# Linear attention, causal attention and two passes of expert-gated attention

A Trainium2 kernel in raw Bass, and a series of changes to it. Each change is traced through the code, then its result is given.

The kernel runs four stages on one core: linear attention, a switch stage with top-two expert gates per head, causal attention, and the switch stage again, all on a residual kept in `x_res`. The Tensor engine fills eight PSUM banks `B[0]` to `B[7]`, the Scalar engine takes exponentials and high halves, Pool takes low halves, and Vector reduces maxima, builds `gates` and accumulates the gated experts. A switch stage runs 33 iterations through `over_iterations`, each of 16 `kt` steps that interleave attention of one block with row maxima of the next, queries of the one after and output units of the one before. Expert weights arrive in 16 chunks through four `stage` slots. All order between engines comes from hand-written semaphore counts, and so does order within one engine where queue order is not enough.

## The inputs

The reference program's inputs, by name, type and shape:

~~~text
L0_attn_a_x: float32 [1, 2048, 128]
L0_attn_a_Wq: float32 [128, 128]
L0_attn_a_bq: float32 [128]
L0_attn_a_Wk: float32 [128, 128]
L0_attn_a_bk: float32 [128]
L0_attn_a_Wv: float32 [128, 128]
L0_attn_a_bv: float32 [128]
L0_attn_a_Wo: float32 [128, 128]
L0_attn_a_bo: float32 [128]
L0_attn_b_g_ln: float32 [128]
L0_attn_b_Wq: float32 [128, 128]
L0_attn_b_Wkv: float32 [128, 256]
L0_attn_b_Wo: float32 [128, 128]
L0_ffn_q_w: float32 [1024, 128]
L0_ffn_k_w: float32 [1024, 128]
L0_ffn_v_w: float32 [64, 128, 128]
L0_ffn_o_w: float32 [64, 128, 128]
L0_ffn_sel_v_w: float32 [64, 128]
L0_ffn_sel_o_w: float32 [64, 128]
L0_ffn_route_scale: float32 [1]
~~~

## The kernel

This version passes the check below. Parts that the changes do not touch are left out, as marked.

~~~python
from contextlib import ExitStack
import math
import concourse.bass as bass
from concourse import mybir
F32 = mybir.dt.float32
F16 = mybir.dt.float16
BF16 = mybir.dt.bfloat16
ALU = mybir.AluOpType
ACT = mybir.ActivationFunctionType
AX = mybir.AxisListType
P = 128
T = 2048
NT = T // P
BLK = 512
NB = T // BLK
TPB = BLK // P
EPS = 1e-5
HA = 16
DA = P // HA
SCALE_A = DA ** -0.5
ROWS = 32
GROUPS = P // ROWS
HF = 8
EX = 8
SCALE_F = P ** -0.5
QUADS = HF * EX // 4
G_X = 64.0
G_W = 1024.0
G_Y = 128.0
G_C = 256.0
G_S = G_X * G_Y
ONE_K = 2048.0
G_M = G_S / ONE_K
SLOTS_C = 5
AHEAD_C = 4
LOG_P = 8 * math.log(2.0)
def hybrid_program(nc, x_in, Wq, bq, Wk, bk, Wv, bv, Wo, bo, g_ln, Wbq, Wbkv, Wbo,
                   q_w, k_w, v_w, o_w, sel_v_w, sel_o_w, route_scale, out):
    with ExitStack() as ctx:
        def sem(name):
            return ctx.enter_context(nc.semaphore(name))
        def sb(name, shape, dt=F32, stack=ctx):
            return stack.enter_context(nc.sbuf_tensor(name, shape, dt))
# ... lines 44 to 71 left out
            def sa(name, shape, dt=F32):
                return sb(name, shape, dt, a)
# ... lines 74 to 95 left out
            def sf(name, shape, dt=F32):
                return sb(name, shape, dt, a)
# ... lines 98 to 124 left out
            def sc(name, shape, dt=F32):
                return sb(name, shape, dt, a)
# ... lines 127 to 142 left out
        B = [ctx.enter_context(nc.psum_tensor(f"bank{i}", [P, BLK], F32)) for i in range(8)]
        ds = bass.ds
        def quarter(i):
            return i >> 2 if isinstance(i, int) else (i >> 2).with_bounds(min_val=i.min_val >> 2, max_val=i.max_val >> 2)
# ... lines 147 to 171 left out
        def top_half(x):
            return x.bitcast(BF16)[:, 1::2]
        def norm_vector(v, k, src, dst):
# ... lines 175 to 183 left out
            v.wait_ge(s["root"], k + 1)
            v.reciprocal(lnv[:, 2, :], lnv[:, 1, :]).then_inc(s["chain"], 1)
            v.wait_ge(s["chain"], 5 * k + 1)
            v.tensor_tensor(lnv[:, 3, :], lnv[:, 2, :], lnv[:, 2, :], ALU.mult).then_inc(s["chain"], 1)
            v.wait_ge(s["chain"], 5 * k + 2)
            v.tensor_tensor(lnv[:, 4, :], lnv[:, 3, :], lnv[:, 0, :], ALU.mult).then_inc(s["chain"], 1)
            v.wait_ge(s["chain"], 5 * k + 3)
            v.tensor_scalar(lnv[:, 3, :], lnv[:, 4, :], -0.5, 1.5, ALU.mult, ALU.add).then_inc(s["chain"], 1)
            v.wait_ge(s["chain"], 5 * k + 4)
            v.tensor_tensor(lnv[:, 5, :], lnv[:, 3, :], lnv[:, 2, :], ALU.mult).then_inc(s["chain"], 1)
            v.wait_ge(s["chain"], 5 * k + 5)
            for t in range(NT):
                v.tensor_scalar(dst[:, t, :], src[:, t, :], mv[:, t, 0:1], lnv[:, 5, t:t + 1],
# ... lines 197 to 200 left out
        def linear_tensor(pe):
# ... lines 202 to 214 left out
            for g in range(2):
                pe.wait_ge(qk_cen, 2 * HF // 2 * (g + 1))
                for h in range(HF // 2):
                    hh = g * HF // 2 + h
# ... lines 219 to 277 left out
        def linear_scalar(a):
# ... lines 279 to 300 left out
            for n in range(NT // 2):
                ps = B[2 + n % 2][:, :].rearrange("p (r a c) -> p r a c", r=2, a=2)
                a.wait_ge(s["k_ps"], n + 1)
                if n >= 2:
                    a.wait_ge(s["k"], n - 1)
                a.activation(k_exp[:, n % 2, :, :], ps[:, :, 0, :], ACT.Exp).then_inc(s["k_exp"], 1)
                a.activation(k_pos[:, n % 2, :, :], ps[:, :, 0, :], ACT.Relu).then_inc(s["k_pos"], 1)
                a.activation(v_nat[:, 2 * n:2 * n + 2, 0:P], ps[:, :, 1, :], ACT.Copy).then_inc(s["v"], 1)
            experts_scalar(a, 0, 3)
            for b in range(NB):
                a.wait_ge(s["at_ps"], b + 1)
                a.activation(aT[:, b * BLK:(b + 1) * BLK], B[4 + b % 2][:, :], ACT.Copy).then_inc(s["at"], 1)
            experts_scalar(a, 3, 8)
        def linear_vector(v):
            s = a_s
            v.memset(v_nat[:, :, P:P + 1], 1.0).then_inc(vconst, 1)
            v.wait_ge(ld_x, 16)
            norm_vector(v, 0, x_res, xn)
            v.wait_ge(ld_qk, 32)
            v.tensor_copy(cen[:, :, :], qk_w[:, :, :, 0]).then_inc(s["cen"], 1)
            v.wait_ge(s["cen"], 1)
            for h in range(HF):
                for w in range(2):
                    v.tensor_scalar(qk_w[:, w, h, :], qk_w[:, w, h, :], cen[:, w, h:h + 1], None,
# ... lines 325 to 359 left out
                    ins = v.tensor_tensor(
                        a_nat[:, b % 2, 2 * n:2 * n + 2, :].rearrange("p t (h c) -> p t h c", c=DA),
                        nd[n][:, :, 0:P].rearrange("p t (h c) -> p t h c", c=DA),
                        r.broadcast_to([P, 2, HA, DA]), ALU.mult)
                ins.then_inc(s["an"], 1)
            for b in range(NB):
                v.wait_ge(s["y_ps"], b + 1)
                xr = x_res[:, b * TPB:(b + 1) * TPB, :].rearrange("p a b -> p (a b)")
                v.tensor_tensor(xr, B[6 + b % 2][:, :], xr, ALU.add).then_inc(s["res"], 1)
        def expert_parts(n):
            h = n // 2
            return (x[:, h * EX:(h + 1) * EX, :].rearrange("p a b -> p (a b)")
                    for x in ((vw_hi, vw_lo), (ow_hi, ow_lo))[n % 2])
        def experts_scalar(a, n0, n1):
            for n in range(n0, n1):
                hi, _ = expert_parts(n)
                a.wait_ge(ld_e[n % 4], 16 * (n // 4 + 1))
                a.activation(stage[:, n % 4, :], stage[:, n % 4, :], ACT.Copy, scale=G_W).then_inc(e_up, 1)
                a.wait_ge(e_up, n + 1)
                a.activation(hi, stage[:, n % 4, :], ACT.Copy).then_inc(e_hi, 1)
        def experts_pool(g):
            for n in range(2 * HF):
                hi, lo = expert_parts(n)
                g.wait_ge(e_hi, n + 1)
                g.tensor_tensor(lo, stage[:, n % 4, :], hi, ALU.subtract).then_inc(e_lo, 1)
        def loads(sp):
            sp.dma_start(x_res[:, :, :], x_in.rearrange("b (t p) c -> p (b t) c", p=P)).then_inc(ld_x, 16)
            for w, src in enumerate((Wq, Wk, Wv, Wo)):
                sp.dma_start(w_nat[:, w, :], src).then_inc(ld_w, 16)
            col = lambda x: x.rearrange("(p a) -> p a", a=1)
            row = lambda x: x.rearrange("(a c) -> a c", a=1)
# ... lines 391 to 402 left out
            sp.dma_start(wbo[:, :], Wbo).then_inc(ld_c, 16)
            for n in range(2 * HF):
                src, h = (v_w, o_w)[n % 2], n // 2
                if n >= 4:
                    sp.wait_ge(e_lo, n - 3)
                sp.dma_start(stage[:, n % 4, :].rearrange("p (e c) -> p e c", e=EX),
                             src[h * EX:(h + 1) * EX].rearrange("e p c -> p e c")).then_inc(ld_e[n % 4], 16)
        def constants_pool(g):
            g.memset(ident[:, :], 0.0).then_inc(zeroed, 1)
            g.memset(head_mask[:, :], 1.0).then_inc(zeroed, 1)
            g.wait_ge(zeroed, 1)
            g.affine_select(out=ident[:, :], in_=ident[:, :], compare_op=ALU.not_equal, fill=1.0,
                            base=0, pattern=[[-1, P]], channel_multiplier=1).then_inc(consts, 1)
            g.wait_ge(consts, 1)
            g.tensor_copy(ident16[:, :], ident[:, :]).then_inc(consts, 1)
            g.memset(ones[:, :], 1.0).then_inc(consts, 1)
            hm = head_mask[:, :].rearrange("p (h c) -> p h c", c=DA)
            g.wait_ge(zeroed, 2)
            g.affine_select(out=hm, in_=hm, compare_op=ALU.is_ge, fill=0.0, base=0,
                            pattern=[[-DA, HA], [0, DA]], channel_multiplier=1).then_inc(consts, 1)
            g.wait_ge(consts, 4)
            g.affine_select(out=hm, in_=hm, compare_op=ALU.is_ge, fill=0.0, base=DA - 1,
                            pattern=[[DA, HA], [0, DA]], channel_multiplier=-1).then_inc(consts, 1)
        def causal_constants_pool(g):
            for n, x in enumerate((place[:, :, :, :], hd_mk[:, :, :], dg[:, :, :], big_id[:, :], row_one[:, :])):
                g.memset(x, 0.0).then_inc(zeroed, 1)
            g.wait_ge(zeroed, 7)
            heads = ident16[:, :].rearrange("p (h c) -> p h c", c=DA)
            for kind, part, b in ((0, 0, 0), (0, 0, 1), (0, 1, 2), (1, 0, 0), (1, 1, 1), (1, 0, 2)):
                g.tensor_copy(place[:, kind, part, :].rearrange("p (h r) -> p h r", r=ROWS)
                              [:, :, 1 + b * DA:1 + (b + 1) * DA], heads).then_inc(consts_c, 1)
            g.memset(row_one[0:1, :], ONE_K).then_inc(consts_c, 1)
            g.affine_select(out=hd_mk[:, :, :], in_=hd_mk[:, :, :], base=0, compare_op=ALU.not_equal, fill=1.0,
                            pattern=[[-ROWS, GROUPS], [-1, ROWS]], channel_multiplier=1).then_inc(consts_c, 1)
            g.affine_select(out=big_id[:, :], in_=big_id[:, :], base=0, pattern=[[-1, P]],
                            compare_op=ALU.not_equal, fill=2.0 ** 60, channel_multiplier=1).then_inc(consts_c, 1)
            g.affine_select(out=dg[:, 0, :], in_=dg[:, 0, :], base=0, pattern=[[-1, P]],
                            compare_op=ALU.is_ge, fill=-2.0 ** 60, channel_multiplier=1).then_inc(consts_c, 1)
            g.affine_select(out=dg[:, 1, :], in_=dg[:, 1, :], base=0, pattern=[[1, P]],
                            compare_op=ALU.is_ge, fill=-2.0 ** 60, channel_multiplier=-1).then_inc(consts_c, 1)
        NI = HF * NB
        EXTRA_MX = (5, 7, 11)
        MX_AT = [[] for _ in range(NT)]
        for u in range(NT):
            MX_AT[[k for k in range(13) for _ in range(1 + (k in EXTRA_MX))][u]].append(u)
        MX_BANK = [7 if u in [x[1] for x in MX_AT if len(x) > 1] else 4 for u in range(NT)]
        MX_LAST = [max([w for w in range(u) if MX_BANK[w] == MX_BANK[u]], default=None) for u in range(NT)]
        def first_units():
            steps = []
            for kt in range(NT):
                steps.append([(0, kt + 2, q) for q in range(2) if kt + 2 < NT])
                if kt >= 8:
                    steps[-1].append((1, (kt - 8) // 2, kt % 2))
            return steps
        HEAD_START = [(0, t, q) for t in range(2) for q in range(2)]
        FIRST = first_units()
        FIRST_DONE = [(h, t) for h, t, q in HEAD_START + [u for st in FIRST for u in st] if q == 1]
        def parts(i):
            lo, hi = (i, i) if isinstance(i, int) else (i.min_val, i.max_val)
            return dict(att=hi < NI, mx=hi + 1 < NI, y=hi + 2 < NI, v=hi < NI - NB, o=lo >= 1)
        def f_mx(i):
            return parts(i)["mx"]
        def unit_base(i):
            if isinstance(i, int) and i == 0:
                return 2 * NT
            lo = i if isinstance(i, int) else i.min_val
            if lo < NI - NB:
                return i * 16 + (2 * NT + 8 - 16)
            return i * 8 + (2 * NT + 8 - 16 + 8 * (NI - NB))
        def over_iterations(eng, body):
            body(0)
            for i in range(1, NB):
                body(i)
            with eng.Fori(NB, NI - NB) as i:
                body(i)
            with eng.Fori(NI - NB, NI - 2) as i:
                body(i)
            body(NI - 2)
            body(NI - 1)
            body(NI)
        def switch_tensor(pe, k):
            s = f_s[k]
            def queries(j):
                h, b = quarter(j), j & 3
                xs = [x[:, ds(b * BLK, BLK)] for x in (x_hi, x_lo)]
                pe.matmul(B[7][:, :], m_hi[:, h, :], xs[0], start=True, stop=False)
                pe.matmul(B[7][:, :], m_hi[:, h, :], xs[1], start=False, stop=False)
                pe.matmul(B[7][:, :], m_lo[:, h, :], xs[0], start=False, stop=True).then_inc(s["y_ps"], 1)
            def max_unit(j, u, bank, ready=None):
# ... lines 492 to 494 left out
                if ready is not None:
                    pe.wait_ge(s["mx"], ready)
                pe.matmul(B[bank][:, :], y_hi[:, j & 3, t * P:(t + 1) * P], xk_hi[:, kb * BLK:(kb + 1) * BLK],
                          start=True, stop=True).then_inc(s["mx_ps"], 1)
# ... lines 499 to 535 left out
            def unit(n, par, parts3, w_hi, w_lo, first):
                if not first:
                    pe.wait_ge(s["gated"], n * 4 - 4)
                hi, lo = parts3
# ... lines 540 to 544 left out
            def v_unit(n, par, h, t, q, first=False):
                ts = ds(t * P, P)
                ws = ds(h * EX + 4 * q, 4)
                unit(n, par, (x_hi[:, ts], x_lo[:, ts]), vw_hi[:, ws, :], vw_lo[:, ws, :], first)
            def o_unit(n, par, h, t, q):
                ts = slice(t * P, (t + 1) * P)
                ws = ds(h * EX + 4 * q, 4)
                unit(n, par, (cT[:, 0, ts], cT[:, 1, ts]), ow_hi[:, ws, :], ow_lo[:, ws, :], False)
            def turn_context(i):
                if parts(i)["att"]:
                    pe.wait_ge(s["row"], i + 1)
                pe.wait_ge(s["c_hi"], i)
                pe.wait_ge(s["c_lo"], i)
                turned = B[7][:, :].bitcast(F16)
                for w in range(2):
                    for t in range(TPB):
                        mm = pe.transpose(turned[:, w * BLK + t * P:w * BLK + (t + 1) * P],
                                          c16[:, w, t, :], ident16[:, :])
                mm.then_inc(s["ct_ps"], 1)
            def max_at(i, kt, second):
                if not f_mx(i) or len(MX_AT[kt]) <= second:
                    return
                u = MX_AT[kt][second]
                if u == 0 or MX_BANK[u] == 4:
                    ready = i * 16 + (17 + MX_LAST[u]) if u else i * 16 + 16
                else:
                    f = parts(i)
                    if kt < 8 and f["o"]:
                        pe.wait_ge(s["ct"], i)
                    elif kt > 8 and f["y"]:
                        pe.wait_ge(s["y_lo"], i + 3)
                    ready = None if MX_LAST[u] is None else i * 16 + (17 + MX_LAST[u])
                max_unit(i + 1, u, MX_BANK[u], ready)
            def body(i):
                f = parts(i)
                first = isinstance(i, int) and i == 0
                ub = unit_base(i)
                n0 = len(HEAD_START)
                for kt in range(NT):
                    max_at(i, kt, 0)
                    if first:
                        if kt == 8 and k == 0:
                            pe.wait_ge(e_lo, 2 * HF)
                        for h, t, q in FIRST[kt]:
                            v_unit(n0, n0 % 2, h, t, q)
                            n0 += 1
                    elif f["v"] and kt < 8:
                        v_unit(ub + kt, kt % 2, quarter(i) + 1, (i & 3) * TPB + kt // 2, kt % 2)
                    if f["o"] and kt == 3:
                        turn_context(i)
                    if f["o"] and kt >= 8:
                        if kt == 8:
                            pe.wait_ge(s["ct"], i)
                        j = i - 1
                        m = kt - 8
                        o_unit(ub + (8 if f["v"] else 0) + m, m % 2, quarter(j), m // 2, m % 2)
                    if f["y"] and kt == 8:
                        pe.wait_ge(s["mx"], i * 16 + (17 + MX_AT[7][1]))
                        queries(i + 2)
                    if f["mx"] and kt == 13:
                        pe.wait_ge(s["mx"], i * 16 + 32)
                        shift_rows(i + 1)
                    if f["att"]:
                        context(i, kt)
                        max_at(i, kt, 1)
                        if kt < NT - 2:
                            scores(i, kt + 2)
                        elif f["mx"]:
                            scores(i + 1, kt + 2 - NT)
            pe.wait_ge(ln_s["xn"], NT * (2 + 3 * k))
# ... lines 615 to 626 left out
            pe.wait_ge(s["x_lo"], NB)
            queries(0)
            pe.wait_ge(s["y_lo"], 1)
            queries(1)
            pe.wait_ge(s["xk"], 4)
            for u in range(NT):
                max_unit(0, u, 4 + u % 3, u - 2 if u >= 3 else None)
            pe.wait_ge(s["y_lo"], 2)
            shift_rows(0)
            scores(0, 0)
            scores(0, 1)
            if k == 0:
                pe.wait_ge(e_lo, 1)
            pe.wait_ge(s["mx"], NT)
            for n, (h, t, q) in enumerate(HEAD_START):
                v_unit(n, n % 2, h, t, q, first=n < 2)
# ... lines 643 to 649 left out
        def switch_scalar(a, k):
# ... lines 651 to 657 left out
            for b in range(NB):
                a.wait_ge(s["lg_ps"], b + 1)
                a.activation(gp[:, b * TPB:(b + 1) * TPB, :].rearrange("p a b -> p (a b)"), B[4 + b][:, :],
                             ACT.Sigmoid).then_inc(s["lg"], 1)
            def queries(j):
                a.wait_ge(s["y_ps"], j + 1)
                a.activation(y_hi[:, j & 3, :], B[7][:, :], ACT.Copy,
                             scale=G_Y / (G_X * G_W)).then_inc(s["y_hi"], 1)
            def row(j):
                a.wait_ge(s["sh_ps"], j + 1)
                a.activation(y_hi[0:1, j & 3, :], B[7][0:1, :], ACT.Copy).then_inc(s["row"], 1)
            def exps(j, kt):
                n = j * 16 + kt
                a.wait_ge(s["st_ps"], n + 1)
                early = isinstance(j, int) and j == 0
                if not (early and kt < 4):
                    a.wait_ge(s["pv_ps"], n - 3)
                a.activation(p32[:, kt % 4, :], B[kt % 2][:, :], ACT.Exp,
                             scale=1.0 / G_S).then_inc(s["p"], 1)
            def v_part(h, t, tt, n):
                a.wait_ge(s["vsum"], n + 1)
                a.activation(v_hi[:, h & 1, t, 0:P], v32[:, tt, :], ACT.Copy).then_inc(s["v_hi"], 1)
            def body(i):
                f = parts(i)
                for kt in range(NT):
                    if f["att"] and kt == NT - 1:
                        a.wait_ge(s["pv_ps"], i * 16 + 16)
                        if f["o"]:
                            a.wait_ge(s["c32"], i)
                        for t in range(2):
                            a.activation(c_raw[:, 2 * t:2 * t + 2, :].rearrange("p a b -> p (a b)"),
                                         B[2 + t][:, 0:2 * (P + 1)], ACT.Copy).then_inc(s["c_raw"], 1)
                    if f["mx"] and kt == 13:
                        row(i + 1)
                    if f["att"]:
                        if kt < NT - 2:
                            exps(i, kt + 2)
                        elif f["mx"]:
                            exps(i + 1, kt + 2 - NT)
                    if f["o"] and kt == 1:
                        a.wait_ge(s["c32"], i)
                        a.activation(c16[:, 0, :, :].rearrange("p a b -> p (a b)"),
                                     c32[:, :, :].rearrange("p a b -> p (a b)"), ACT.Copy).then_inc(s["c_hi"], 1)
                    if f["o"] and kt == 4:
                        a.wait_ge(s["ct_ps"], i)
                        a.activation(cT[:, :, :].rearrange("p a b -> p (a b)"),
                                     B[7][:, :].bitcast(F16), ACT.Copy).then_inc(s["ct"], 1)
                    if isinstance(i, int) and i == 0:
                        first_parts(kt, v_part)
                    elif f["v"] and kt in (2, 4, 6, 8):
                        tt = kt // 2 - 1
                        v_part(quarter(i) + 1, (i & 3) * TPB + tt, tt, i * TPB + (NT + tt))
                    if f["y"] and kt == 8:
                        queries(i + 2)
            queries(0)
            queries(1)
            if k == 0:
                experts_scalar(a, 8, 2 * HF)
            row(0)
            exps(0, 0)
            exps(0, 1)
            a.wait_ge(s["ones"], 1)
            for n in range(2):
                v_part(0, n, n, n)
            over_iterations(a, body)
        def switch_pool(g, k):
            s = f_s[k]
            def p_part(j, kt):
                g.wait_ge(s["p"], j * 16 + (kt + 1))
                if not (isinstance(j, int) and j == 0 and kt < 4):
                    g.wait_ge(s["pv_ps"], j * 16 + (kt - 3))
                g.tensor_tensor(p_lo[:, kt % 4, :], p32[:, kt % 4, :], top_half(p32[:, kt % 4, :]),
                                ALU.subtract).then_inc(s["p_lo"], 1)
            def v_part(h, t, tt, n):
                g.wait_ge(s["v_hi"], n + 1)
                g.tensor_tensor(v_lo[:, h & 1, t, :], v32[:, tt, :], v_hi[:, h & 1, t, 0:P],
                                ALU.subtract).then_inc(s["v_lo"], 1)
            def body(i):
                f = parts(i)
                for kt in range(NT):
                    if f["att"]:
                        if kt < NT - 2:
                            p_part(i, kt + 2)
                        elif f["mx"]:
                            p_part(i + 1, kt + 2 - NT)
                    if isinstance(i, int) and i == 0:
                        first_parts(kt, v_part)
                    elif f["v"] and kt in (3, 5, 7, 9):
                        tt = kt // 2 - 1
                        v_part(quarter(i) + 1, (i & 3) * TPB + tt, tt, i * TPB + (NT + tt))
            g.wait_ge(s["xk"], 2)
            g.memset(xk_hi[0:1, :], ONE_K).then_inc(s["xk"], 1)
            g.memset(xk_lo[0:1, :], 0.0).then_inc(s["xk"], 1)
            p_part(0, 0)
            p_part(0, 1)
            for n in range(2):
                v_part(0, n, n, n)
            over_iterations(g, body)
        def switch_vector(v, k):
            s = f_s[k]
            prev = a_s["res"] if k == 0 else c_s["res"]
            v.wait_ge(prev, NB)
            norm_vector(v, 1 + 3 * k, x_res, xn)
# ... lines 761 to 769 left out
            for e in range(EX):
                v.memset(tie[:, e:e + 1], float(EX - e)).then_inc(s["choice"], 1)
            chain = [EX]
            v_gain, o_gain = G_X / (G_X * G_W), 1.0 / (G_C * G_W)
            def queries(j):
                v.wait_ge(s["y_hi"], j + 1)
                v.scalar_tensor_tensor(y_lo[:, j & 3, :], B[7][:, :], G_Y / (G_X * G_W), y_hi[:, j & 3, :],
                                       ALU.mult, ALU.subtract).then_inc(s["y_lo"], 1)
            def max_unit(j, u, bank):
                v.wait_ge(s["mx_ps"], j * 16 + (u + 1))
                v.tensor_reduce(mx[:, u // NB, u % NB:u % NB + 1], B[bank][:, :], AX.X,
                                ALU.max).then_inc(s["mx"], 1)
            def shift_of(j):
                v.wait_ge(s["mx"], j * 16 + 16)
                v.tensor_reduce(negm[:, :], mx[:, :, :], AX.X, ALU.max, negate=True).then_inc(s["negm"], 1)
                v.wait_ge(s["negm"], j + 1)
                v.tensor_scalar(shift[:, :], negm[:, :], G_M / G_S, G_M * LOG_P,
                                ALU.mult, ALU.add).then_inc(s["shift"], 1)
            def choice_step(n, half, h0, h1):
                nh = h1 - h0
                cs = slice(half * 64 + h0 * EX, half * 64 + h1 * EX)
                prob, gate = gp[:, :, cs], gates[:, :, cs]
                four = lambda x: x.rearrange("p t (h e) -> p t h e", e=EX)
                one = lambda n: g1[:, n, 0:NT * nh]
                over = lambda n: one(n).rearrange("p (t h a) -> p t h a", h=nh, a=1).broadcast_to([P, NT, nh, EX])
                ties = tie[:, :].rearrange("p (a b e) -> p a b e", a=1, b=1).broadcast_to([P, NT, nh, EX])
                A, C = gt[:, 0, :, 0:nh * EX], gt[:, 1, :, 0:nh * EX]
                v.wait_ge(s["choice"], chain[0])
                chain[0] += 1
                if n == 0:
                    ins = v.tensor_reduce(one(0), four(prob), AX.X, ALU.max)
                elif n == 1:
                    ins = v.tensor_tensor(four(A), four(prob), over(0), ALU.is_equal)
                elif n == 2:
                    ins = v.tensor_tensor(four(C), four(A), ties, ALU.mult)
                elif n == 3:
                    ins = v.tensor_reduce(one(2), four(C), AX.X, ALU.max)
                elif n == 4:
                    ins = v.tensor_tensor(four(A), four(C), over(2), ALU.is_equal)
                elif n == 5:
                    ins = v.scalar_tensor_tensor(C, A, -4.0, prob, ALU.mult, ALU.add)
                elif n == 6:
                    ins = v.tensor_reduce(one(1), four(C), AX.X, ALU.max)
                elif n == 7:
                    ins = v.tensor_tensor(four(gate), four(C), over(1), ALU.is_equal)
                elif n == 8:
                    ins = v.tensor_tensor(four(C), four(gate), ties, ALU.mult)
                elif n == 9:
                    ins = v.tensor_reduce(one(2), four(C), AX.X, ALU.max)
                elif n == 10:
                    ins = v.tensor_tensor(four(gate), four(C), over(2), ALU.is_equal)
                elif n == 11:
                    ins = v.tensor_tensor(C, A, gate, ALU.add)
                elif n == 12:
                    ins = v.tensor_tensor(A, C, prob, ALU.mult)
                elif n == 13:
                    ins = v.tensor_tensor(one(2), one(0), one(1), ALU.add)
                elif n == 14:
                    ins = v.tensor_scalar(one(0), one(2), 1e-9, None, ALU.max)
                elif n == 15:
                    ins = v.reciprocal(one(1), one(0))
                elif n == 16:
                    ins = v.tensor_scalar(one(2), one(1), rs_col[:, 0:1], (v_gain, o_gain)[half],
                                          ALU.mult, ALU.mult)
                else:
                    ins = v.tensor_tensor(four(gate), four(A), over(2), ALU.mult)
                ins.then_inc(s["choice"], 1)
            CHOICE_STEPS = 18
            CHOICES = {1: (1, 0, 2), 2: (0, 2, HF), 3: (1, 2, HF)}
            def choice_at(i, kt):
                if i > 1 and kt == 0 or i == 1 and kt == 8:
                    v.wait_ge(s["choice"], chain[0])
                for n in range(CHOICE_STEPS):
                    if n * (7 if i == 1 else NT) // CHOICE_STEPS == kt:
                        choice_step(n, *CHOICES[i])
            def gate_unit(n, par, tile, col, q, even, odd):
                v.wait_ge(s["vo_ps"], n + 1)
                for r in range(4):
                    acc = (even, odd)[r % 2]
                    ps = B[5 + par][:, r * P:(r + 1) * P]
                    gate = gates[:, tile, ds(col + r, 1)]
                    fresh = q == 0 and r < 2 and (acc is odd or even is not odd and fresh_even[0])
                    if fresh:
                        v.tensor_scalar(acc, ps, gate, None, ALU.mult).then_inc(s["gated"], 1)
                    else:
                        if not (q == 0 and r < 2):
                            v.wait_ge(s["gated"], n * 4 + (r - 1))
                        v.scalar_tensor_tensor(acc, ps, gate, acc, ALU.mult, ALU.add).then_inc(s["gated"], 1)
# ... lines 858 to 860 left out
            def v_gates(n, par, h, t, tt, q, first):
                fresh_even[0] = True
                gate_unit(n, par, t, h * EX + 4 * q, q, va[:, tt, 0, :], va[:, tt, 1, :])
                if q == 1:
                    if first is not None:
                        v.wait_ge(s["v_lo"], first)
                    v.tensor_tensor(v32[:, tt, :], va[:, tt, 0, :], va[:, tt, 1, :], ALU.add).then_inc(s["vsum"], 1)
            def o_gates(n, par, h, t, tt, q):
                fresh_even[0] = False
                xr = x_res[:, t, :]
                gate_unit(n, par, t, P // 2 + h * EX + 4 * q, q, xr, o_b[:, tt % 2, :])
                if q == 1:
                    v.tensor_tensor(xr, xr, o_b[:, tt % 2, :], ALU.add).then_inc(s["res"], 1)
            def max_at(i, kt, second):
                if f_mx(i) and len(MX_AT[kt]) > second:
                    u = MX_AT[kt][second]
                    max_unit(i + 1, u, MX_BANK[u])
            def body(i):
                f = parts(i)
                first = isinstance(i, int) and i == 0
                ub = unit_base(i)
                n0 = len(HEAD_START)
                i_choice = isinstance(i, int) and i in CHOICES
                if not isinstance(i, int) and i.min_val == NB:
                    v.wait_ge(s["choice"], chain[0])
                j = i - 1
                for kt in range(NT):
                    max_at(i, kt, 0)
                    if f["mx"] and kt == 12:
                        shift_of(i + 1)
                    if i_choice:
                        choice_at(i, kt)
                    if first:
                        for h, t, q in FIRST[kt]:
                            slot = FIRST_DONE.index((h, t))
                            v_gates(n0, n0 % 2, h, t, slot % TPB, q, slot - TPB + 1 if slot >= TPB else None)
                            n0 += 1
                    elif f["v"] and kt < 8:
                        tt = kt // 2
                        v_gates(ub + kt, kt % 2, quarter(i) + 1, (i & 3) * TPB + tt, tt, kt % 2,
# ... lines 901 to 909 left out
                        v.wait_ge(s["c_hi"], i)
                        v.tensor_tensor(c16[:, 1], c32[:, :, :], c16[:, 0], ALU.subtract).then_inc(s["c_lo"], 1)
                    if f["o"] and kt >= 8:
                        m = kt - 8
                        if m == 0 and not (isinstance(i, int) and i == 1):
                            v.wait_ge(s["res"], j * TPB)
                        o_gates(ub + (8 if f["v"] else 0) + m, m % 2, quarter(j), (j & 3) * TPB + m // 2,
                                m // 2, m % 2)
                    max_at(i, kt, 1)
                    if f["y"] and kt == 8:
                        queries(i + 2)
            v.wait_ge(s["lg"], NB)
            queries(0)
            queries(1)
            for u in range(NT):
                max_unit(0, u, 4 + u % 3)
            shift_of(0)
            for n in range(CHOICE_STEPS):
                choice_step(n, 0, 0, 2)
            v.wait_ge(s["choice"], chain[0])
            for n, (h, t, q) in enumerate(HEAD_START):
                v_gates(n, n % 2, h, t, t, q, None)
            over_iterations(v, body)
        UNITS = [(t, kb) for t in range(NT) for kb in range(t // TPB + 1)]
        STEPS = [(b, kt) for b in range(NB) for kt in range(TPB * (b + 1))]
        NS = len(STEPS)
        EXTRA_C = 6
        UNIT_AT = [[] for _ in range(NS)]
        for u in range(NS):
            UNIT_AT[[k for k in range(NS - EXTRA_C) for _ in range(1 + (k % 5 == 4))][u]].append(u)
        SHIFT_AT = [next(k for k in range(NS) if 2 * (b + 1) * (b + 2) - 1 in UNIT_AT[k]) for b in range(NB)]
        ROW_AT = [k + 2 for k in SHIFT_AT]
        SCORE_BANK, UNIT_BANK = (0, 1, 3), (4, 5, 6)
        LO_AHEAD = 3
        ON_VECTOR = [n % 3 == 2 for n in range(NS)]
        LO_RANK = [sum(x == ON_VECTOR[n] for x in ON_VECTOR[:n + 1]) for n in range(NS)]
        def lo_part(eng, s, h, n):
            _, q0, q1, _ = step_span(n)
            slot = n % SLOTS_C
            eng.wait_ge(s["p"], h * NS + (n + 1))
            eng.tensor_tensor(pl_c[:, slot, 0:q1 - q0], p_c[:, slot, 0:q1 - q0],
                              top_half(p_c[:, slot, 0:q1 - q0]),
                              ALU.subtract).then_inc(s["lo_v" if ON_VECTOR[n] else "lo_g"], 1)
        def lo_parts(eng, s, h, n, nxt, vector):
            m = (n + LO_AHEAD) % NS
            if ON_VECTOR[m] == vector and (n + LO_AHEAD < NS or nxt):
                lo_part(eng, s, h if n + LO_AHEAD < NS else h + 1, m)
        def unit_span(u):
            t, kb = UNITS[u]
            return t, kb, min(BLK, (t + 1) * P - kb * BLK)
        def step_span(n):
            b, kt = STEPS[n]
            return kt, max(b * BLK, kt * P), (b + 1) * BLK, kt * P >= b * BLK
        def over_heads(eng, body):
            body(0, True, True)
# ... lines 965 to 968 left out
        def causal_tensor(pe):
# ... lines 970 to 976 left out
            def keys_queries(n):
                b = n % NB
                pe.wait_ge(s["xt"], b + 1)
                if n >= 2:
                    pe.wait_ge(s["kq_lo"], n - 1)
                pe.matmul(B[4 + n % 2][:, :], wbkv[:, 0:P] if n < NB else wbq[:, :],
                          xT[:, b * BLK:(b + 1) * BLK], start=True, stop=True).then_inc(s["kq_ps"], 1)
            def stack(n):
                kind = n // NB
                pe.wait_ge(s["kq_lo"], n + 1)
                for g in range(GROUPS):
                    m = GROUPS * n + g
                    if m >= 4:
                        pe.wait_ge(s["st_v" if m % 2 else "st_a"], (m - 4) // 2 + 1)
                    for part, kq in ((0, kq_hi), (1, kq_lo)):
                        mm = pe.matmul(B[m % 4][:, :], place[:, kind, part, g * P:(g + 1) * P],
# ... lines 993 to 1011 left out
            def max_unit(h, u):
# ... lines 1013 to 1015 left out
                if u >= 3:
                    pe.wait_ge(s["mx"], h * NS + (u - 2))
                elif not (isinstance(h, int) and h == 0):
                    pe.wait_ge(s["mx"], h * NS)
                o = B[UNIT_BANK[u % 3]]
                last = kb == t // TPB
# ... lines 1022 to 1048 left out
            def context(h, n):
# ... lines 1050 to 1053 left out
                kind = ON_VECTOR[n]
                pe.wait_ge(s["lo_v" if kind else "lo_g"], h * ON_VECTOR.count(kind) + LO_RANK[n])
                for t in range(q0 // P, q1 // P):
                    c = t * P - q0
# ... lines 1058 to 1098 left out
        def causal_scalar(a):
# ... lines 1100 to 1106 left out
            def hi(n):
# ... lines 1108 to 1110 left out
                a.activation(kq_hi[:, n % 2, :], B[4 + n % 2][:, :], ACT.Copy,
                             scale=G_X if n < NB else G_Y * SCALE_A).then_inc(s["kq_hi"], 1)
            hi(0)
            hi(1)
# ... lines 1115 to 1134 left out
            def row(h, b):
                a.wait_ge(s["sh_ps"], h * NB + (b + 1))
                a.activation(q_hd[0:1, h & 1, b * BLK:(b + 1) * BLK], B[7][0:1, :],
                             ACT.Copy).then_inc(s["row"], 1)
            def exps(h, n):
                _, q0, q1, _ = step_span(n)
                a.wait_ge(s["s_ps"], h * NS + (n + 1))
                if not (isinstance(h, int) and h == 0 and n < SLOTS_C):
                    a.wait_ge(s["pv_ps"], h * NS + (n - (SLOTS_C - 1)))
                a.activation(p_c[:, n % SLOTS_C, 0:q1 - q0], B[SCORE_BANK[n % 3]][:, 0:q1 - q0], ACT.Exp,
                             scale=1.0 / G_S).then_inc(s["p"], 1)
# ... lines 1146 to 1167 left out
        def causal_pool(g):
            s = c_s
            def body(h, nxt, _):
                for n in range(NS):
                    lo_parts(g, s, h, n, nxt, False)
            for n in range(LO_AHEAD):
                if not ON_VECTOR[n]:
                    lo_part(g, s, 0, n)
            over_heads(g, body)
        def causal_vector(v):
            s = c_s
            v.wait_ge(f_s[0]["res"], NT * HF)
            norm_vector(v, 2, x_res, xn)
            v.wait_ge(ln_s["xn"], 3 * NT)
# ... lines 1182 to 1215 left out
            def max_unit(h, u):
                t, kb, w = unit_span(u)
                v.wait_ge(s["mx_ps"], h * NS + (u + 1))
                v.tensor_reduce(cmx[:, t, kb:kb + 1], B[UNIT_BANK[u % 3]][:, 0:w], AX.X, ALU.max).then_inc(s["mx"], 1)
            def shift_of(h, b):
                bs = slice(b * TPB, (b + 1) * TPB)
                v.wait_ge(s["mx"], h * NS + 2 * (b + 1) * (b + 2))
                v.tensor_reduce(cneg[:, bs], cmx[:, bs, :], AX.X, ALU.max, negate=True).then_inc(s["neg"], 1)
                v.wait_ge(s["neg"], h * NB + (b + 1))
                v.tensor_scalar(csh[:, bs], cneg[:, bs], G_M / G_S, G_M * LOG_P,
                                ALU.mult, ALU.add).then_inc(s["shift"], 1)
# ... lines 1227 to 1235 left out
            def body(h, nxt, nxt2):
                for n in range(NS):
# ... lines 1238 to 1242 left out
                    lo_parts(v, s, h, n, nxt, True)
                    if n == 2 and not (isinstance(h, int) and h == 0):
                        outputs(h - 1)
                    if n == NS - AHEAD_C and nxt2:
# ... lines 1247 to 1255 left out
            for b in range(NB):
                shift_of(0, b)
            for n in range(LO_AHEAD):
                if ON_VECTOR[n]:
                    lo_part(v, s, 0, n)
# ... lines 1261 to 1267 left out
        def _(sp):
            loads(sp)
            sp.wait_ge(f_s[1]["res"], NT * HF)
            sp.dma_start(out.rearrange("b (t p) c -> p (b t) c", p=P), x_res[:, :, :]).then_inc(out_done, 16)
            sp.wait_ge(out_done, 16)
        @block.tensor
        def _(pe):
            linear_tensor(pe)
            switch_tensor(pe, 0)
            causal_tensor(pe)
            switch_tensor(pe, 1)
        @block.scalar
        def _(a):
            linear_scalar(a)
            switch_scalar(a, 0)
            causal_scalar(a)
            switch_scalar(a, 1)
        @block.vector
        def _(v):
            linear_vector(v)
            switch_vector(v, 0)
            causal_vector(v)
            switch_vector(v, 1)
        @block.gpsimd
        def _(g):
            constants_pool(g)
            experts_pool(g)
            causal_constants_pool(g)
            switch_pool(g, 0)
            causal_pool(g)
            switch_pool(g, 1)
_INS = ['L0_attn_a_x', 'L0_attn_a_Wq', 'L0_attn_a_bq', 'L0_attn_a_Wk', 'L0_attn_a_bk', 'L0_attn_a_Wv',
        'L0_attn_a_bv', 'L0_attn_a_Wo', 'L0_attn_a_bo', 'L0_attn_b_g_ln', 'L0_attn_b_Wq', 'L0_attn_b_Wkv',
        'L0_attn_b_Wo', 'L0_ffn_q_w', 'L0_ffn_k_w', 'L0_ffn_v_w', 'L0_ffn_o_w', 'L0_ffn_sel_v_w',
        'L0_ffn_sel_o_w', 'L0_ffn_route_scale']
def kernel(**inputs):
# ... lines 1304 to 1309 left out
    for name in _INS:
        a = _np.ascontiguousarray(inputs[name])
        arrays[f"in_{name}_dram"] = a
        args.append(nc.dram_tensor(f"in_{name}_dram", a.shape, _mybir.dt.from_np(a.dtype), kind="ExternalInput").ap())
    shape = inputs['L0_attn_a_x'].shape
    args.append(nc.dram_tensor("out_0_dram", shape, F32, kind="ExternalOutput").ap())
    hybrid_program(nc, *args)
    r = _run(nc, [arrays], core_ids=[0])
    return r.results[0]["out_0_dram"]
~~~

## The check

Each version is built for the chip and then run in the instruction-level simulator with its race detector on. The run must end, and the outputs must be finite and agree with the reference within bounds. A version can fail by a data race (a PSUM bank conflict among them), a semaphore race, a deadlock, NaN or inf, wrong values, a read of memory that it has not written, or a refusal by the build. The simulator fills memory that was never written with NaN and refuses most reads of bytes that still belong to an earlier tile.

## Change 1, to the kernel above

~~~diff
--- before.py
+++ after.py
@@ -837,8 +837,6 @@
             CHOICE_STEPS = 18
             CHOICES = {1: (1, 0, 2), 2: (0, 2, HF), 3: (1, 2, HF)}
             def choice_at(i, kt):
-                if i > 1 and kt == 0 or i == 1 and kt == 8:
-                    v.wait_ge(s["choice"], chain[0])
                 for n in range(CHOICE_STEPS):
                     if n * (7 if i == 1 else NT) // CHOICE_STEPS == kt:
                         choice_step(n, *CHOICES[i])
@@ -881,8 +879,6 @@
                 ub = unit_base(i)
                 n0 = len(HEAD_START)
                 i_choice = isinstance(i, int) and i in CHOICES
-                if not isinstance(i, int) and i.min_val == NB:
-                    v.wait_ge(s["choice"], chain[0])
                 j = i - 1
                 for kt in range(NT):
                     max_at(i, kt, 0)
~~~

The change removes the Vector engine's own waits on `s["choice"]` in `choice_at` and at the start of the iterations from `NB` on. Two things are to be checked: whether `o_gates` from `kt == 8` of iteration 1 reads `gates` only after that iteration's last `choice_step` has landed, and whether iterations from `NB` on read `gates` columns from iterations 2 and 3 only after those writes landed.

In iteration 1, `n * 7 // CHOICE_STEPS` spreads the 18 steps over `kt` 0 to 6. Step 17 falls at `kt == 6` and writes `gates` columns 64 to 79. Behind it in the same `kt`, `v_gates` runs unit 46, since `unit_base(1)` is 40. Its `r == 2` waits for `s["gated"]` at 46 * 4 + 1 = 185, the increment of its own `r == 0`. The Trainium skill's PSUM page calls the Vector queue strict FIFO, so step 17 lies before that completion. `o_gates` from `kt == 8` on reads columns 64 to 71, and the order holds.

In iterations 2 and 3, `choice_step` 0 at `kt == 0` itself waits for `chain[0]`, 44 and then 62, which the removed line only repeated. Step 17 falls at `kt == 15`, and behind it `o_gates` runs a unit whose `r == 2` waits for the increment of its `r == 0`. Columns 16 to 63 are therefore complete before iteration 4 reads column 16, and columns 80 to 127 before iteration 9 reads column 80.

Verdict: it passes the check.

Result: the version passed the check.

## Change 2, to the kernel above

~~~diff
--- before.py
+++ after.py
@@ -580,11 +580,13 @@
                 first = isinstance(i, int) and i == 0
                 ub = unit_base(i)
                 n0 = len(HEAD_START)
+                if k == 0 and not isinstance(i, int) and i.min_val == NB:
+                    pe.wait_ge(e_lo, 2 * HF)
                 for kt in range(NT):
                     max_at(i, kt, 0)
                     if first:
                         if kt == 8 and k == 0:
-                            pe.wait_ge(e_lo, 2 * HF)
+                            pe.wait_ge(e_lo, 3)
                         for h, t, q in FIRST[kt]:
                             v_unit(n0, n0 % 2, h, t, q)
                             n0 += 1
~~~

The change lowers the Tensor engine's wait on `e_lo` at `kt == 8` of iteration 0 to 3 and adds a wait for `2 * HF` from iteration `NB` on. Two things are to be checked: whether every `v_unit` and `o_unit` of iterations 0 to 3 reads only weight chunks covered by `e_lo` at 3, and whether the added wait precedes every read of a later chunk.

`expert_parts(n)` gives even chunks to the V weights and odd chunks to the O weights of head `n // 2`. `experts_pool` counts `e_lo` once per chunk, each time after `g.wait_ge(e_hi, n + 1)`, and the Trainium skill's TensorE page states per-Q7 strict FIFO. So 3 means that chunks 0, 1 and 2 are there, high and low: V of head 0, O of head 0, V of head 1. `FIRST` uses head 1 only from `kt == 8`, behind the lowered wait. In iterations 1 to 3, `quarter(i) + 1` is 1 and `quarter(j)` with `j = i - 1` is 0, so only chunks 2 and 1 are read.

Chunk 4 is first read at `i == 4`, where `quarter(i) + 1` is 2, and chunk 3 at `i == 5`. `eng.Fori(NB, NI - NB)` has `i.min_val` 4, so the wait for 16 heads that body, ahead of its first `v_unit`. Pool makes 16 increments in `experts_pool`, which stands before `switch_pool` in its queue, and Scalar gives the last `e_hi` before its own iterations, so the wait can be met.

Verdict: it passes the check.

Result: the version passed the check.

## Change 3, to the kernel above

~~~diff
--- before.py
+++ after.py
@@ -689,6 +689,8 @@
                                          B[2 + t][:, 0:2 * (P + 1)], ACT.Copy).then_inc(s["c_raw"], 1)
                     if f["mx"] and kt == 13:
                         row(i + 1)
+                    if f["y"] and kt == 8:
+                        queries(i + 2)
                     if f["att"]:
                         if kt < NT - 2:
                             exps(i, kt + 2)
@@ -698,7 +700,7 @@
                         a.wait_ge(s["c32"], i)
                         a.activation(c16[:, 0, :, :].rearrange("p a b -> p (a b)"),
                                      c32[:, :, :].rearrange("p a b -> p (a b)"), ACT.Copy).then_inc(s["c_hi"], 1)
-                    if f["o"] and kt == 4:
+                    if f["o"] and kt == 5:
                         a.wait_ge(s["ct_ps"], i)
                         a.activation(cT[:, :, :].rearrange("p a b -> p (a b)"),
                                      B[7][:, :].bitcast(F16), ACT.Copy).then_inc(s["ct"], 1)
~~~

On the Scalar engine the change moves `queries(i + 2)` ahead of `exps` within `kt == 8` and the copy into `cT` from `kt == 4` to `kt == 5`. Two things are to be checked: whether `queries` waits only for a `y_ps` that needs no later Scalar work, and whether the Tensor engine's `s["ct"]` wait in `max_at` and Scalar's `st_ps` wait in `exps` can both be met.

The inserted `queries(i + 2)` waits for `s["y_ps"]` at `i + 3`. The Tensor engine's own `queries` stands before `context(i, 8)` and `scores(i, 10)`, so the wait asks for no later `exps`. The old `queries(i + 2)` behind `v_part` still stands, however, and Scalar calls `queries(2)` twice in iteration 0. The first call raises `s["y_hi"]` to 3, which releases Vector's `queries(2)` to read `B[7]` and `y_hi[:, 2, :]`. The second finds `s["y_ps"]` at 3 already, reads `B[7]` again and rewrites `y_hi[:, 2, :]`. Nobody waits for `s["y_lo"]` at 3 before the Tensor engine's `kt == 11`, so nothing orders the two reads. The Trainium skill's PSUM page counts two readers of one bank and quadrant as a collision.

A second fault lies at the other place. Unit 6 uses bank 7 at `kt == 5`, so `max_at` waits for `s["ct"]` ahead of `scores(i, 7)`, while Scalar now copies `cT` only after `exps(i, 7)`, which needs those scores. That circle needs `f["o"]`, hence iteration 1; the collision comes in iteration 0.

Verdict: it fails with a data race.

Result: the version failed with a data race.

~~~text
PsumBankConflict: PSUM bank conflict (core 0): Activation READ(bank7) and the earlier DVE READ(bank7) both use PSUM bank 7, partitions 0-31, and nothing orders them: the earlier instruction is DVE instruction #334 and engine Activation is only synchronized with DVE instructions through #329. Two engines may not access one 2048-byte PSUM bank within the same 32-partition quadrant at the same time, reads included and whether or not their bytes overlap (here partitions 0-127 on DVE and 0-127 on Activation): the bank is one single-ported RAM per partition and the hardware does not arbitrate. On trn2 the NEFF runs to completion and NRT reports TRAINIUM_NC_ERROR_TYPE_PSUM_COLLISION (NRT_EXEC_COMPLETED_WITH_ERR, code 1004), a colliding read can return corrupted data and a colliding Activation or DVE write is mostly dropped; measured for every pairing of a PE write, an Activation read or write and a DVE read or write in one block, clean across quadrants and across banks. Order the two with a semaphore wait, or put them on different banks. (neuron-cc's scheduler fences such pairs, in a pass concourse does not run; Tile serializes the accesses to each PSUM bank.)
[cut]
~~~

## Change 4, on top of change 1

~~~diff
--- before.py
+++ after.py
@@ -922,7 +922,6 @@
             shift_of(0)
             for n in range(CHOICE_STEPS):
                 choice_step(n, 0, 0, 2)
-            v.wait_ge(s["choice"], chain[0])
             for n, (h, t, q) in enumerate(HEAD_START):
                 v_gates(n, n % 2, h, t, t, q, None)
             over_iterations(v, body)
~~~

The change removes the Vector engine's wait on `s["choice"]` between the first `choice_step` sequence and the `HEAD_START` units. Two things are to be checked: whether the first `gate_unit` reads `gates` only after the last `choice_step` has written them, and whether the `choice_step` calls of iteration 1 reuse `gt` and `g1` only after the first sequence has finished with them.

The eight memsets of `tie` bring `s["choice"]` to 8, and step n of the first sequence waits for 8 + n. Step 17 thus waits for 25, which covers steps 0 to 16, and itself writes `gates` columns 0 to 15. Next in the Vector queue stands `v_gates` for unit 0. Its `gate_unit` waits for `s["vo_ps"]` at 1, which the Tensor engine gives after `pe.wait_ge(s["mx"], NT)`; those maxima all precede the choice steps. `r == 0` is `fresh`, so it waits for no `s["gated"]` and reads `gates` column 0 at once as its per-partition scalar.

No wait for 26 stands between step 17 and that read. The Trainium skill's VectorE page says that the drain between Vector instructions does not make such a read safe: a scalar operand written by the instruction in front is read stale.

At the second place, `choice_step` 0 of iteration 1 waits for `chain[0]`, then 26, so `gt` and `g1` are reused only after step 17. The read of `gates` in unit 0 comes before that wait and remains a race.

Verdict: it fails with a data race.

Result: the version failed with a data race.

~~~text
RaceCondition: Single-core race (core 0)
READ(gates) without proper synchronization with prior op WRITE(gates) which is DVE instruction #219, but this READ is only synchronized with DVE instructions through #218.
Prior Instruction I-14461 : DVE TensorTensor wait:S[f0_choice]>=25 out=[dt.float32@gates_set:[[2048, 128], [128, 16], [1, 16]]] in=[dt.float32@gt_set:[[2048, 128], [64, 16], [1, 16]], dt.float32@g1_set+256:[[384, 128], [1, 32], [0, 8]]] op=AluOpType.mult  update:S[f0_choice]++1
[cut]
~~~

## Change 5, to the kernel above

~~~diff
--- before.py
+++ after.py
@@ -590,7 +590,7 @@
                             n0 += 1
                     elif f["v"] and kt < 8:
                         v_unit(ub + kt, kt % 2, quarter(i) + 1, (i & 3) * TPB + kt // 2, kt % 2)
-                    if f["o"] and kt == 3:
+                    if f["o"] and kt == 5:
                         turn_context(i)
                     if f["o"] and kt >= 8:
                         if kt == 8:
@@ -599,7 +599,7 @@
                         m = kt - 8
                         o_unit(ub + (8 if f["v"] else 0) + m, m % 2, quarter(j), m // 2, m % 2)
                     if f["y"] and kt == 8:
-                        pe.wait_ge(s["mx"], i * 16 + (17 + MX_AT[7][1]))
+                        pe.wait_ge(s["mx"], i * 16 + (17 + MX_AT[EXTRA_MX[0]][1]))
                         queries(i + 2)
                     if f["mx"] and kt == 13:
                         pe.wait_ge(s["mx"], i * 16 + 32)
~~~

On the Tensor engine the change moves `turn_context` from `kt == 3` to `kt == 5` and takes the unit awaited before `queries(i + 2)` from `MX_AT[EXTRA_MX[0]]` instead of `MX_AT[7]`. Two things are to be checked: whether `turn_context` and the `s["ct"]` wait in `max_at` can complete at `kt == 5`, and whether every bank 7 unit issued before `queries` is reduced before `B[7]` is overwritten.

Scalar copies `cT` at `kt == 4`, after `exps(i, 6)`, and waits there for `s["ct_ps"]`. The Tensor engine issues `scores(i, 6)` at its `kt == 4` and then reaches `turn_context` at 5, whose `s["row"]`, `s["c_hi"]` and `s["c_lo"]` come from earlier steps. `max_at(i, 5, 1)` waits for `s["ct"]` only afterwards, so the first place closes without a circle.

`EXTRA_MX` is (5, 7, 11), so units 6, 9 and 14 use bank 7, with unit 9 at `kt == 7`. `MX_AT[EXTRA_MX[0]][1]` is 6, and in iteration 1 the wait before `queries(3)` asks `s["mx"]` for 16 + 23 = 39. Unit 9's reduction makes it 42. At `kt == 8` unit 10 waits for 41, that is unit 8, and `o_unit` 48 waits for `s["gated"]` at 188, which Vector reaches at its `kt == 6`. Neither covers unit 9; in iteration 0, unit 22's wait for 84 did, being given at Vector's `kt == 8`. In iteration 1 the three query matmuls can write `B[7]` while Vector still reduces unit 9 from it.

Verdict: it fails with a data race.

Result: the version failed with a data race.

~~~text
PsumBankConflict: PSUM bank conflict (core 0): DVE READ(bank7) and the earlier PE WRITE(bank7) both use PSUM bank 7, partitions 0-31, and nothing orders them: the earlier instruction is PE instruction #761 and engine DVE is only synchronized with PE instructions through #751. Two engines may not access one 2048-byte PSUM bank within the same 32-partition quadrant at the same time, reads included and whether or not their bytes overlap (here partitions 0-127 on PE and 0-127 on DVE): the bank is one single-ported RAM per partition and the hardware does not arbitrate. On trn2 the NEFF runs to completion and NRT reports TRAINIUM_NC_ERROR_TYPE_PSUM_COLLISION (NRT_EXEC_COMPLETED_WITH_ERR, code 1004), a colliding read can return corrupted data and a colliding Activation or DVE write is mostly dropped; measured for every pairing of a PE write, an Activation read or write and a DVE read or write in one block, clean across quadrants and across banks. Order the two with a semaphore wait, or put them on different banks. (neuron-cc's scheduler fences such pairs, in a pass concourse does not run; Tile serializes the accesses to each PSUM bank.)
[cut]
~~~
